# Moving the first half's combine into the second half's routed-expert phase, with new staging buffers, banks and DMA schedule

A Trainium2 kernel in raw Bass for eight cores, reviewed for correctness before it was run.

## The reference

~~~python
import numpy as np
import jax
import jax.numpy as jnp
def _softmax(x, axis=-1):
    return jax.nn.softmax(x, axis=axis)
def _gelu(x):
    return jax.nn.gelu(x, approximate=True)
def _silu(x):
    return jax.nn.silu(x)
def _sigmoid(x):
    return jax.nn.sigmoid(x)
def _layernorm(x, axis=-1, eps=1e-5):
    m = jnp.mean(x, axis=axis, keepdims=True)
    v = jnp.var(x, axis=axis, keepdims=True)
    return (x - m) / jnp.sqrt(v + eps)
def _scatter_add(tgt, idx, src, axis=0):
    return tgt.at[idx].add(src)
def _segment_sum(src, seg, n):
    return jax.ops.segment_sum(src, seg, n)
kernel_name = 'mk_sandwich_d1_jaxref_1024_5518d8'
def setup_inputs(seed: int = 0):
    np.random.seed(seed)
    _w = jnp.asarray
    def _L0_attn_setup():
        import jax, jax.numpy as jnp
        from jax import lax
        import numpy as np
        D_MODEL = 1024
        D_STATE = 16
        D_CONV = 4
        EXPAND = 2
        D_INNER = EXPAND * D_MODEL
        B, L = (2, 2048)
        key = jax.random.key(seed)
        ks = jax.random.split(key, 8)
        s = 0.02
        x = jax.random.normal(ks[0], (B, L, D_MODEL), dtype=jnp.float32)
        in_proj_w = jax.random.normal(ks[1], (D_MODEL, 2 * D_INNER), dtype=jnp.float32) * s
        conv_w = jax.random.normal(ks[2], (D_INNER, 1, D_CONV), dtype=jnp.float32) * 0.2
        conv_b = jax.random.normal(ks[3], (D_INNER,), dtype=jnp.float32) * 0.02
        x_proj_w = jax.random.normal(ks[4], (D_INNER, 2 * D_STATE + 1), dtype=jnp.float32) * s
        dt_w = jax.random.normal(ks[5], (D_INNER,), dtype=jnp.float32) * 0.1
        dt_b = jnp.full((D_INNER,), -2.0, dtype=jnp.float32)
        A_log = jnp.log(jnp.broadcast_to(jnp.arange(1, D_STATE + 1, dtype=jnp.float32), (D_INNER, D_STATE)))
        Dp = jnp.ones((D_INNER,), dtype=jnp.float32)
        out_proj_w = jax.random.normal(ks[6], (D_INNER, D_MODEL), dtype=jnp.float32) * s
        return {'x': x, 'in_proj_w': in_proj_w, 'conv_w': conv_w, 'conv_b': conv_b, 'x_proj_w': x_proj_w, 'dt_w': dt_w, 'dt_b': dt_b, 'A_log': A_log, 'D': Dp, 'out_proj_w': out_proj_w}
    _L0_attn_in = _L0_attn_setup()
    def _L0_ffn_setup():
        import jax, jax.numpy as jnp
        import numpy as np
        B, L, D = (2, 2048, 1024)
        E = 15
        H = D * 1
        K = 3
        T = 1.0
        key = jax.random.key(seed)
        ks = jax.random.split(key, 12)
        s = 0.02
        return {'x': jax.random.normal(ks[0], (B, L, D), dtype=jnp.float32), 'router_W': jax.random.normal(ks[1], (D, E), dtype=jnp.float32) * s, 'router_b': jnp.zeros((E,), dtype=jnp.float32), 'sW1': jax.random.normal(ks[2], (D, H), dtype=jnp.float32) * s, 'sb1': jnp.zeros((H,), dtype=jnp.float32), 'sW2': jax.random.normal(ks[3], (H, D), dtype=jnp.float32) * s, 'sb2': jnp.zeros((D,), dtype=jnp.float32), 'eW1': jax.random.normal(ks[4], (E, D, H), dtype=jnp.float32) * s, 'eb1': jnp.zeros((E, H), dtype=jnp.float32), 'eW2': jax.random.normal(ks[5], (E, H, D), dtype=jnp.float32) * s, 'eb2': jnp.zeros((E, D), dtype=jnp.float32)}
    _L0_ffn_in = _L0_ffn_setup()
    _d = {
        "L0_attn_x": _L0_attn_in["x"],
        "L0_attn_in_proj_w": _L0_attn_in["in_proj_w"],
        "L0_attn_conv_w": _L0_attn_in["conv_w"],
        "L0_attn_conv_b": _L0_attn_in["conv_b"],
        "L0_attn_x_proj_w": _L0_attn_in["x_proj_w"],
        "L0_attn_dt_w": _L0_attn_in["dt_w"],
        "L0_attn_dt_b": _L0_attn_in["dt_b"],
        "L0_attn_A_log": _L0_attn_in["A_log"],
        "L0_attn_D": _L0_attn_in["D"],
        "L0_attn_out_proj_w": _L0_attn_in["out_proj_w"],
        "L0_ffn_router_W": _L0_ffn_in["router_W"],
        "L0_ffn_router_b": _L0_ffn_in["router_b"],
        "L0_ffn_sW1": _L0_ffn_in["sW1"],
        "L0_ffn_sb1": _L0_ffn_in["sb1"],
        "L0_ffn_sW2": _L0_ffn_in["sW2"],
        "L0_ffn_sb2": _L0_ffn_in["sb2"],
        "L0_ffn_eW1": _L0_ffn_in["eW1"],
        "L0_ffn_eb1": _L0_ffn_in["eb1"],
        "L0_ffn_eW2": _L0_ffn_in["eW2"],
        "L0_ffn_eb2": _L0_ffn_in["eb2"],
    }
    _x0 = _d["L0_attn_x"]
    _d["L0_attn_x"] = jax.random.normal(jax.random.fold_in(jax.random.key(seed), 1), (8, 2048, 1024), dtype=_x0.dtype)
    del _x0
    return _d
def reference(L0_attn_x, L0_attn_in_proj_w, L0_attn_conv_w, L0_attn_conv_b, L0_attn_x_proj_w, L0_attn_dt_w, L0_attn_dt_b, L0_attn_A_log, L0_attn_D, L0_attn_out_proj_w, L0_ffn_router_W, L0_ffn_router_b, L0_ffn_sW1, L0_ffn_sb1, L0_ffn_sW2, L0_ffn_sb2, L0_ffn_eW1, L0_ffn_eb1, L0_ffn_eW2, L0_ffn_eb2):
    def _L0_attn_ref(x, in_proj_w, conv_w, conv_b, x_proj_w, dt_w, dt_b, A_log, D, out_proj_w):
        import jax, jax.numpy as jnp
        from jax import lax
        import numpy as np
        D_MODEL = 1024
        D_STATE = 16
        D_CONV = 4
        EXPAND = 2
        D_INNER = EXPAND * D_MODEL
        B, L = (2, 2048)
        b, l, _ = x.shape
        d_inner, d_state = A_log.shape
        d_conv = conv_w.shape[-1]
        xz = jnp.einsum('bld,de->ble', x, in_proj_w)
        x_, z = jnp.split(xz, 2, axis=-1)
        xc = jnp.transpose(x_, (0, 2, 1))
        xc = lax.conv_general_dilated(xc, conv_w, window_strides=(1,), padding=[(d_conv - 1, 0)], feature_group_count=d_inner, dimension_numbers=('NCH', 'OIH', 'NCH'))
        xc = xc + conv_b[None, :, None]
        x_ = jax.nn.silu(jnp.transpose(xc, (0, 2, 1)))
        bcd = jnp.einsum('ble,ep->blp', x_, x_proj_w)
        Bm = bcd[..., :d_state]
        C = bcd[..., d_state:2 * d_state]
        dt = jax.nn.softplus(bcd[..., -1:] * dt_w + dt_b)
        A = -jnp.exp(A_log)
        dA = jnp.exp(dt[..., None] * A)
        dBx = (dt * x_)[..., None] * Bm[:, :, None, :]
        def step(h, inp):
            dA_t, dBx_t, C_t = inp
            h = dA_t * h + dBx_t
            y_t = jnp.einsum('bdn,bn->bd', h, C_t)
            return (h, y_t)
        h0 = jnp.zeros((b, d_inner, d_state), dtype=x.dtype)
        xs = (jnp.swapaxes(dA, 0, 1), jnp.swapaxes(dBx, 0, 1), jnp.swapaxes(C, 0, 1))
        _, ys = lax.scan(step, h0, xs)
        y = jnp.swapaxes(ys, 0, 1) + x_ * D
        y = y * jax.nn.silu(z)
        return jnp.einsum('ble,ed->bld', y, out_proj_w)
    def _L0_ffn_ref(x, router_W, router_b, sW1, sb1, sW2, sb2, eW1, eb1, eW2, eb2):
        import jax, jax.numpy as jnp
        import numpy as np
        B, L, D = (2, 2048, 1024)
        E = 15
        H = D * 1
        K = 3
        T = 1.0
        b, l, d = x.shape
        n = b * l
        xt = x.reshape(n, d)
        shared = jax.nn.relu(xt @ sW1 + sb1) @ sW2 + sb2
        logits = xt @ router_W + router_b
        probs = jax.nn.softmax(logits / T, axis=-1)
        top_p, top_i = jax.lax.top_k(probs, K)
        cw = jnp.zeros((n, E), dtype=probs.dtype)
        cw = cw.at[jnp.arange(n)[:, None], top_i].set(top_p)
        h = jax.nn.relu(jnp.einsum('nd,edh->neh', xt, eW1) + eb1)
        ye = jnp.einsum('neh,ehd->ned', h, eW2) + eb2
        routed = jnp.einsum('ned,ne->nd', ye, cw)
        return (shared + routed).reshape(b, l, d)
    x = L0_attn_x
    x = x + _layernorm(_L0_attn_ref(_layernorm(x, axis=-1), L0_attn_in_proj_w, L0_attn_conv_w, L0_attn_conv_b, L0_attn_x_proj_w, L0_attn_dt_w, L0_attn_dt_b, L0_attn_A_log, L0_attn_D, L0_attn_out_proj_w), axis=-1)
    x = x + _layernorm(_L0_ffn_ref(_layernorm(x, axis=-1), L0_ffn_router_W, L0_ffn_router_b, L0_ffn_sW1, L0_ffn_sb1, L0_ffn_sW2, L0_ffn_sb2, L0_ffn_eW1, L0_ffn_eb1, L0_ffn_eW2, L0_ffn_eb2), axis=-1)
    return x
~~~

## The kernel before

This version passed the check below.

Parts that the change does not touch are left out, as marked.

~~~python
import contextlib
import numpy as np
import concourse.bass as bass
import concourse.mybir as mybir
from concourse.bass_utils import run_bass_kernel_spmd
F32 = mybir.dt.float32
F16 = mybir.dt.float16
BF16 = mybir.dt.bfloat16
I32 = mybir.dt.int32
U32 = mybir.dt.uint32
AL = mybir.AluOpType
ACT = mybir.ActivationFunctionType
AX = mybir.AxisListType
D = 1024
DI = 2048
L = 2048
NS = 16
NE = 15
NG = 16
T = 512
NQ = L // T
NB = L // 128
EPS = 1e-5
XR = 20
HB = 8
NSU = 4
NU = NSU + NE
CAP = 256
NRT = 2 * NE
SHARED = NE * CAP
LAST = 256
KC = {}
NCW = 0
# ... lines 34 to 37 left out
NFW = 728 + 3 * NRT + 6 * HB
# ... lines 39 to 45 left out
class Unit:
    def __init__(self, half, expert, part, buf, lead):
        self.half, self.expert, self.part, self.buf, self.lead = half, expert, part, buf, lead
        self.routed = expert < NE
        self.at = {}
def make_units():
    out, pieces = [], []
    def run(members, slots):
        first = len(out)
        for n, (half, expert, part, buf) in enumerate(members):
# ... lines 56 to 68 left out
        return step + 1
    def each(start, *counts):
        n = 0
        while True:
            step = start + n
            for _ in range(counts[n % len(counts)] if step < LAST + 9 else 1):
                yield step
            n = n + 1 if not LAST - 1 <= step < LAST + 8 else LAST + 9 - start
    for q in range(2):
        run([(0, 15, 2 * q, 0)], each(64 * q + 82, 2))
        run([(0, 15, 2 * q + 1, 0)], each(64 * q + 90, 1))
    run([(0, e, 0, 0) for e in range(3)], each(128 + 43, 1, 2))
    run([(1, 15, 0, 0)], each(192 + 13, 2))
    run([(1, 15, 1, 0)], each(192 + 17, 2))
    s = run([(0, e, 0, 0) for e in range(3, NE)], each(192 + 21, 3))
    s = run([(1, 15, 2, 1)], each(max(s, LAST + 9), 1))
    s = run([(1, 15, 3, 1)], each(s, 1))
    run([(1, (NE - 1 + n) % NE, 0, (0, 2, 1, 3)[n % 4]) for n in range(NE)], each(s + 8, 1))
    return out, pieces
UNITS, PIECES = make_units()
END1 = PIECES[-1][0]
def before(i):
    for k in range(i - 1, -1, -1):
        if UNITS[k].buf == UNITS[i].buf:
            return k
    return -1
def loads(i):
    return before(i) < 0 or UNITS[before(i)].expert != UNITS[i].expert
def shared(n):
    return [i for i, u in enumerate(UNITS) if not u.routed and 4 * u.half + u.part == n][0]
def routed_before(i):
    return max([k for k in range(i) if UNITS[k].routed], default=-1)
def early(i):
    return UNITS[i].at[("w1", 0)] < LAST
S14 = shared(6)
E0 = [i for i, u in enumerate(UNITS) if u.half == 1 and u.routed][0]
def comb_steps():
    out = {}
    for b in range(8):
        out[(0, b)] = UNITS[E0].at[("mT", 0)] - 8 + b
        out[(1, b)] = END1 + 5 + b
    return out
def make_plan():
    p = Plan()
    for tb in range(4):
        p.put(p.act, -1, "norm1", 0, tb)
        p.put(p.pe, -1, "lnT", 0, tb)
        p.put(p.act, -1, "ev_lnT", 0, tb)
    p.put(p.dve, -1, "diags")
    p.put(p.act, -1, "consts")
    for g in range(NG + 1):
        if g < NG:
            p.put(p.pe, -1, "xin", 0, g)
            p.put(p.act, -1, "ev_xin", 0, g)
        if g >= 1:
# ... lines 124 to 232 left out
F_KINDS = ("lnT", "xin", "conv", "zin", "xproj", "op", "x3T", "cwT")
T_KINDS = ("logit", "rank", "mT")
# ... lines 235 to 275 left out
def build_program():
# ... lines 277 to 280 left out
    def din(name, shape, dt=F32):
        return nc.dram_tensor(name, list(shape), dt, kind="ExternalInput").ap()
    def dscr(name, shape, dt):
        return nc.dram_tensor(name, list(shape), dt, kind="Internal").ap()
# ... lines 285 to 296 left out
    out_t = nc.dram_tensor("out", [L, D], F32, kind="ExternalOutput").ap()
# ... lines 298 to 309 left out
    with st:
        def sb(name, shape, dt=F32):
            return st.enter_context(nc.sbuf_tensor(name, list(shape), dt))
        def sem(name):
            return st.enter_context(nc.semaphore(name))
# ... lines 315 to 403 left out
        FB = [st.enter_context(nc.psum_tensor("ps_f%d" % i, [128, 512], F32)) for i in range(2)]
        YB = st.enter_context(nc.psum_tensor("ps_y", [128, 512], F32))
        TBK = st.enter_context(nc.psum_tensor("ps_t", [128, 512], F32))
        AB = [st.enter_context(nc.psum_tensor("ps_a%d" % i, [128, 512], F32)) for i in range(2)]
        CB = [st.enter_context(nc.psum_tensor("ps_c%d" % i, [128, 512], F32)) for i in range(2)]
# ... lines 409 to 434 left out
        block = st.enter_context(nc.Block())
        def wbuf(buf, m, piece):
            w = ((wa[:, 0, :], wa[:, 1, :]), (w_late[:, 0, :], w_late[:, 1, :]), (w_xr, w_wr), (w_zr, w_ab))[buf][m]
            return w[:, piece * 4096:(piece + 1) * 4096]
# ... lines 439 to 446 left out
        def xg(a):
            return xgu[:, a, :]
        def x3r(n):
            if n < 7:
                return x3t
            return hv[:].rearrange("p n t -> p (n t)")[:, 0:2048].bitcast(BF16).rearrange("p (k n) -> p k n", k=8)
        def usl(q, tb):
            if q < NQ - 1:
                return xgu[:, tb, :]
            return xlnT[:, 2 * tb:2 * tb + 2, :].rearrange("p a n -> p (a n)")
        def cT(h):
            room = (dg, upre)[h]
            return room[0:16].rearrange("p a n -> p (a n)")[:, 0:1024].bitcast(BF16).rearrange("p (b n) -> p b n", b=HB)
        def xc(h, b):
            if h == 0:
                return (ds[:, 0:D], ds[:, D:2 * D], zr[:, 16:20, :].rearrange("p a n -> p (a n)").bitcast(F32),
                        xr[:, 16:20, :].rearrange("p a n -> p (a n)").bitcast(F32))[b % 4]
            return (w_zr, w_ab)[b // 4][:, 2048 * (b % 4):2048 * (b % 4 + 1)].bitcast(F32)
        def cg(h, b):
            if h == 0:
                if b % 4 >= 2:
                    return w_zr[:, (b % 4 - 2) * 4096:(b % 4 - 1) * 4096]
                return (av, bv)[b % 4].rearrange("p a n t -> p (a n t)")[:, 0:4096].bitcast(BF16)
            return (wa[:, 0, :], wa[:, 1, :], w_xr, w_wr)[b // 2][:, (b % 2) * 4096:(b % 2 + 1) * 4096]
        def banks(h, b):
            return (FB, CB, AB)[b % 3]
        def fbk(task):
            return FB[od.f[task] % 2]
        XT_IX = {key: n for n, key in enumerate(od.xt)}
        XL_IX = {key: n for n, key in enumerate(od.xl)}
        X3_VAL, X2_VAL = {}, {}
        count = [0, 0]
        for n, key in enumerate(od.xl):
            count[n % 2] += key[0] == "l2"
            X3_VAL[key] = 16 * count[n % 2]
        count = [0, 0]
        for n, key in enumerate(od.xt):
            count[n % 2] += key[0] == "l2"
            X2_VAL[key] = 16 * count[n % 2]
        def last_of(ring, slot, q):
            return [k_ for m, k_ in enumerate(ring) if m % 2 == slot and k_[0] == "l2" and k_[1] <= q][-1]
# ... lines 488 to 498 left out
        def sp_prog(sy):
# ... lines 500 to 512 left out
            def load_unit(n):
                u = od.units[n]
                prev = od.units[n - 2]
                sy.wait_ge(p_f, od.f[od.unit_end[prev]] + 1)
                if prev[0] == "w" and prev[1] == 0:
                    sy.wait_ge(d_ws[n % 2], 16 * ((n - 2) // 2 + 1))
# ... lines 519 to 528 left out
            def load_dg(n):
                q, g = n // 16 + 1, n % 16
                if n >= 2:
                    sy.wait_ge(p_f, od.f[("conv", (n - 2) // 16 + 1, (n - 2) % 16)] + 1)
                sy.wait_ge(d_dgs[g % 6], 16 * (g // 6 + 1))
                sy.dma_start(dg[:, n % 2, :], scr_dg[g][:, 0:512]).then_inc(d_dg[n % 2], 16)
            def load_dd(s_):
                if s_ >= 2:
                    sy.wait_ge(p_y, 4 * (s_ - 2) + 1)
                sy.wait_ge(d_dgs[s_ % 16 % 6], 16 * (s_ % 16 // 6 + 1))
                sy.dma_start(dd[:, s_ % 2, :], scr_dg[s_ % 16][:, 512:640]).then_inc(d_dd[s_ % 2], 16)
            def store_bc(q):
                sy.wait_ge(a_bc, q + 1)
                sy.dma_start(scr_dt[q:q + 1, :], bcd[32:33, :]).then_inc(d_bcs, 16)
                sy.wait_ge(a_fev, od.f[("xproj", q)] + 1)
                sy.dma_start(scr_bc[q], bch[:]).then_inc(d_bcs, 16)
                sy.wait_ge(d_bcs, 32 * (q + 1))
# ... lines 546 to 560 left out
            def store_x2(q, tb):
                n = XT_IX[("l2", q, tb)]
                sy.wait_ge(v_x2, 4 * q + tb + 1)
                blk = 4 * q + tb
                sy.dma_start(scr_x2[blk * 128:(blk + 1) * 128, :], xt[:, n % 2, :]).then_inc(d_x2s[n % 2], 16)
# ... lines 566 to 570 left out
            def load_o3(u):
                g = (3, 11)[u]
                sy.wait_ge(p_y, 4 * (48 + g) + 1)
                sy.wait_ge(v_wdt, 48 + g + 1)
                sy.wait_ge(d_wo, 64)
                sy.dma_start(w_o3[:, u, :], scr_out[1, u]).then_inc(d_wo3[u], 16)
            def load_e(i, m, piece):
                x, k = UNITS[i], before(i)
                if k >= 0:
                    if m == 0:
                        sy.wait_ge(p_w1, 4 * k + 2 + 2 * piece)
                    else:
                        sy.wait_ge(p_c, 4 * k + 2 + 2 * piece)
                    if x.buf == 0 and early(k):
                        sy.wait_ge(d_ep[2 * m + piece], 16 * LOAD_IX[k])
                elif x.buf == 1:
                    sy.wait_ge(v_hc, LAST)
                else:
                    sy.wait_ge(p_y, LAST)
                    sy.wait_ge(p_f, od.f[("op", NQ - 1, 1, 3)] + 1)
                    if x.buf == 3:
                        sy.wait_ge(p_cb, 8)
                if x.routed:
                    sy.wait_ge(d_ce[1], 16 * 30)
                else:
                    sy.wait_ge(d_ce[0], 32)
                sy.dma_start(wbuf(x.buf, m, piece), scr_e[x.expert, m, piece]).then_inc(e_done(i, m, piece), 16)
            def store_cw(h):
                sy.wait_ge(v_cwf, 2 * h + 2)
                sy.dma_start(scr_cw[h], pr[:].rearrange("p b e -> p (b e)")).then_inc(d_cw, 16)
            def load_xc(h, b):
                for slot in range(2):
                    sy.wait_ge(d_x2s[slot], X2_VAL[last_of(od.xt, slot, 2 * h + 1)])
                if h == 0:
                    if b < 2:
                        sy.wait_ge(p_y, LAST)
                        sy.wait_ge(v_wdt, LAST // 4)
                    elif b < 4:
                        sy.wait_ge(p_y, LAST)
                        sy.wait_ge(p_f, od.f[("op", NQ - 1, 1, 3)] + 1)
                    else:
                        sy.wait_ge(d_xc[b - 4], 48)
                else:
                    last = max(i for i, u in enumerate(UNITS) if u.buf == 3)
                    if b < 4:
                        sy.wait_ge(p_w1, 4 * last + 2 * (b // 2) + 2)
                    else:
                        sy.wait_ge(p_c, 4 * last + 2 * (b // 2 - 2) + 2)
                blk = 8 * h + b
                sy.dma_start(xc(h, b), scr_x2[blk * 128:(blk + 1) * 128, :]).then_inc(d_xc[b], 16)
            def load_cg(h, b):
                if h == 0:
                    if b < 2:
                        sy.wait_ge(p_y, LAST)
                    elif b < 4:
                        sy.wait_ge(p_f, od.f[("op", NQ - 1, 1, 3)] + 1)
                    else:
                        sy.wait_ge(p_cb, b - 3)
                done = 1 + max(i for i, u in enumerate(UNITS) if u.half == h)
                for rw in range(2):
                    sy.wait_ge(d_ys[rw], 16 * done)
                if h == 1:
                    sy.wait_ge(p_c, 4 * done)
                sy.dma_start(cg(h, b), scr_y[h].rearrange("(t k) n -> t (k n)", k=4)[128 * b:128 * (b + 1), :]
                             ).then_inc(d_xc[b], 16)
            def store_out(h, b):
                blk = 8 * h + b
                sy.wait_ge(v_out, blk + 1)
                sy.dma_start(out_t[blk * 128:(blk + 1) * 128, :], xc(h, b)).then_inc(d_xc[b], 16)
            sy.dma_start(kc[:], pk_c).then_inc(d_c, 16)
            load_xt(0)
            load_xt(1)
            sy.dma_start(km[:], pk_m).then_inc(d_m, 16)
# ... lines 644 to 742 left out
            for b in range(8):
                sy.wait_ge(d_xc[b], 96)
            slow_sp(sy)
        def pool_prog(g):
            def load_first(n):
                if n >= 2:
                    g.wait_ge(p_f, od.f[od.unit_end[od.units[n - 2]]] + 1)
                    g.wait_ge(d_ws[n % 2], 16 * ((n - 2) // 2 + 1))
                g.dma_start(wr[:, n % 2, :], w_in[od.units[n][2]]).then_inc(d_wf[n % 2], 16)
            def gather(i, a):
                x = UNITS[i]
                k = routed_before(i)
                if k >= 0:
                    g.wait_ge(p_t, od.t[("mT", k, a)] + 1)
                g.wait_ge(v_x2, u_read(i))
                for slot in range(2):
                    g.wait_ge(d_x3s[slot], X3_VAL[last_of(od.xl, slot, 2 * x.half + 1)])
# ... lines 760 to 775 left out
            def load_e(i, m, piece):
# ... lines 777 to 784 left out
                else:
                    g.wait_ge(d_ce[0], 32)
                g.dma_start(wbuf(x.buf, m, piece), scr_e[x.expert, m, piece]).then_inc(e_done(i, m, piece), 16)
            def store_y(i, rw):
                x = UNITS[i]
                g.wait_ge(a_cev, 4 * i + 2 + rw + 1)
                if x.routed:
                    g.indirect_dma_start(scr_y[x.half], bass.IndirectOffsetOnAxis(sinfo[:, x.half, 2 * x.expert + rw, 2:3], 0),
# ... lines 793 to 832 left out
        def dve_prog(v):
            cnt = [0]
            def chain(inst):
                inst.then_inc(v_chain, 1)
                cnt[0] += 1
                v.wait_ge(v_chain, cnt[0])
            def stats(src, mv, done):
                v.bn_stats(bst[:, 0, :], src[:, 0:512])
                chain(v.bn_stats(bst[:, 1, :], src[:, 512:1024]))
                chain(v.bn_aggr(mv[:, 0:2], bst[:]))
                v.tensor_scalar(mv[:, 2:3], mv[:, 0:1], -1.0, None, AL.mult).then_inc(done, 1)
            def st2(q, tb):
                v.wait_ge(a_fev, od.f[("op", q, 1, tb)] + 1)
                stats(usl(q, tb), mv2[:, tb, :], v_s2)
            def x2(q, tb):
# ... lines 848 to 850 left out
                if q < NQ - 1:
                    if n >= 2:
                        v.wait_ge(a_n3, n - 1)
                    v.scalar_tensor_tensor(xt[:, x_n % 2, :], usl(q, tb), mv2[:, tb, 3:4], xt[:, x_n % 2, :],
                                           AL.mult, AL.add, accum_out=mv3[:, n % 2, 0:1]).then_inc(v_x2, 1)
                    return
                v.scalar_tensor_tensor(xt[:, x_n % 2, :], usl(q, tb), mv2[:, tb, 3:4], xt[:, x_n % 2, :],
                                       AL.mult, AL.add).then_inc(v_x2, 1)
                if q == NQ - 1:
                    v.wait_ge(v_x2, n + 1)
                    if tb == 0:
                        v.wait_ge(a_n3, n - 1)
# ... lines 863 to 865 left out
            def st4(h, b):
                n = 8 * h + b
                v.wait_ge(p_cb, n + 1)
                ps = banks(h, b)
                v.bn_stats(bst[:, 0, :], ps[0][:])
# ... lines 871 to 873 left out
            def fin(h, b):
                n = 8 * h + b
                v.wait_ge(a_n4, n + 1)
                for dh in range(2):
                    out = xc(h, b)[:, dh * 512:(dh + 1) * 512]
                    inst = v.scalar_tensor_tensor(out, banks(h, b)[dh][:], mv4[:, n % 2, 3:4], out, AL.mult, AL.add)
                inst.then_inc(v_out, 1)
            def r_max(q):
                bs = slice(4 * (q % 2), 4 * (q % 2) + 4)
# ... lines 883 to 1019 left out
        def act_prog(s):
# ... lines 1021 to 1113 left out
            def ev_conv(q, g):
                wait_f(("conv", q, g))
                if 16 * q + g >= XR:
                    s_ = 16 * q + g - XR
                    s.wait_ge(v_wdt, s_ + 1)
                    s.wait_ge(p_y, 4 * s_ + 1)
                s.activation(xr[:, xs(q, g), :], fbk(("conv", q, g))[:], ACT.Identity,
                             bias=k_conv_b[:, g:g + 1]).then_inc(a_fev, 1)
            def silux(q, b):
                s.wait_ge(a_fev, od.f[("conv", q, 4 * b + 3)] + 1)
                sl = xs(q, 4 * b)
                s.activation(xr[:, sl:sl + 4, :], xr[:, sl:sl + 4, :], ACT.Silu).then_inc(a_sx, 1)
            def ev_zin(q, g):
                wait_f(("zin", q, g))
                if (q, g) == (0, 8):
                    for m in range(6):
                        s.wait_ge(d_dgs[m], 16 * len(range(m, NG, 6)))
                s.copy(zr[:, xs(q, g), :], fbk(("zin", q, g))[:]).then_inc(a_fev, 1)
            def siluz(q, b):
                s.wait_ge(a_fev, od.f[("zin", q, 4 * b + 3)] + 1)
                sl = xs(q, 4 * b)
                s.activation(zr[:, sl:sl + 4, :], zr[:, sl:sl + 4, :], ACT.Silu).then_inc(a_sz, 1)
            def ev_xproj(q):
                wait_f(("xproj", q))
                if q >= 1:
                    s.wait_ge(d_bcs, 32 * q)
                s.copy(bcd[32:33, :], fbk(("xproj", q))[32:33, :]).then_inc(a_bc, 1)
                s.copy(bch[:], fbk(("xproj", q))[0:32, :]).then_inc(a_fev, 1)
            def ev_op(q, half, tb):
                task = ("op", q, half, tb)
                wait_f(task)
                if half == 0 and tb == 0:
# ... lines 1146 to 1149 left out
                    else:
                        s.wait_ge(a_fev, od.f[("zin", q, NG - 1)] + 1)
                dst = usl(q, tb)[:, half * 512:(half + 1) * 512]
                if q == NQ - 1:
                    s.copy(dst, fbk(task)[:]).then_inc(a_fev, 1)
                    return
                chain(s.activation(dst, fbk(task)[:], ACT.Square, scale=1.0 / 32, accum_out=mv2[:, tb, 6 + half:7 + half]))
                s.activation(dst, fbk(task)[:], ACT.Identity, accum_out=mv2[:, tb, 4 + half:5 + half]).then_inc(a_fev, 1)
            def ev_x3T(q, tb):
                task = ("x3T", q, tb)
                wait_f(task)
                n = 2 * q + tb // 2
                if n == 7:
                    s.wait_ge(v_hcp, LAST)
                    s.wait_ge(v_hc, LAST)
                elif n >= 1:
                    pq, ptb = (q, 1) if tb >= 2 else (q - 1, 3)
                    s.wait_ge(p_t, od.t[("logit", pq, ptb)] + 1)
                    s.wait_ge(p_w1, 4 * shared(n - 1) + 4)
                s.copy(x3r(n)[:, :, (tb % 2) * 128:(tb % 2 + 1) * 128],
                       fbk(task)[:].bitcast(BF16).rearrange("p (k n) -> p k n", k=8)).then_inc(a_fev, 1)
            def ev_logit(q, tb):
                s.wait_ge(p_t, od.t[("logit", q, tb)] + 1)
# ... lines 1173 to 1186 left out
            def ev_cwT(h):
                wait_f(("cwT", h))
                s.copy(cT(h), fbk(("cwT", h))[0:16, :].bitcast(BF16).rearrange("p (b n) -> p b n", b=HB)
                       ).then_inc(a_fev, 1)
            def ev_mT(i, a):
                s.wait_ge(p_t, od.t[("mT", i, a)] + 1)
                if i >= 1:
                    s.wait_ge(p_w1, 4 * i)
                s.wait_ge(v_x2, u_read(i))
                s.copy(xgT[:, :, a * 128:(a + 1) * 128],
                       TBK[:].bitcast(BF16).rearrange("p (k n) -> p k n", k=8)).then_inc(a_tev, 1)
            def relu(i, c):
# ... lines 1199 to 1202 left out
                for hb in (2 * c, 2 * c + 1):
                    inst = s.activation(hT[:, hb, :], AB[c % 2][:, (hb % 2) * 256:(hb % 2 + 1) * 256], ACT.Relu,
                                        bias=b1[:, UNITS[i].expert, hb:hb + 1])
                inst.then_inc(a_relu, 1)
            def ev_w2(i, dh, rw):
                x = UNITS[i]
# ... lines 1209 to 1213 left out
                scale = sinfo[:, x.half, 2 * x.expert + rw, 1:2].bitcast(F32) if x.routed else 1.0
                s.activation(ysc[:, rw, dh * 512:(dh + 1) * 512], CB[rw][:], ACT.Identity, scale=scale).then_inc(a_cev, 1)
            def dtexp(step):
                s_, j = step // 4, step % 4
                q, g = s_ // 16, s_ % 16
                if j == 0:
                    if g == 0:
                        s.wait_ge(d_dtr, 16 * (q + 1))
                    if s_ >= 2:
                        s.wait_ge(v_wdt, s_ - 1)
                        s.wait_ge(a_a, 4 * (s_ - 1))
                    if g == NG - 1 and q < NQ - 1:
# ... lines 1226 to 1298 left out
        def pe_prog(t):
            def f_free(task):
                f = od.f[task]
                if f >= 2:
                    t.wait_ge(a_fev, f - 1)
                return FB[f % 2]
            def t_free(task):
# ... lines 1306 to 1315 left out
            def lnT(q, tb):
# ... lines 1317 to 1319 left out
                for k in range(8):
                    inst = t.transpose(ps[:].bitcast(BF16)[:, k * 128:(k + 1) * 128],
                                       xl[:, n % 2, k * 128:(k + 1) * 128], k_eye)
                inst.then_inc(p_f, 1)
            def proj(task, q, mg, m):
                ps = f_free(task)
# ... lines 1326 to 1330 left out
                w = w.rearrange("p (m k c) -> p m k c", m=4, k=8)
                t.wait_ge(a_fev, od.f[("lnT", q, 3)] + 1)
                for k in range(8):
                    inst = t.matmul(ps[:], w[:, m, k, :], xlnT[:, k, :], start=(k == 0), stop=(k == 7))
                inst.then_inc(p_f, 1)
            def conv(q, g):
                n = 16 * q + g
# ... lines 1338 to 1341 left out
                else:
                    t.wait_ge(d_dg[n % 2], 16 * (n // 2 - 7))
                    w = dg[:, n % 2, :]
                t.wait_ge(a_fev, od.f[("xin", q, g)] + 1)
                for k in range(4):
                    inst = t.matmul(ps[:], w[:, k * 128:(k + 1) * 128], upre[:, n % 2, k:k + T],
                                    start=(k == 0), stop=(k == 3))
                inst.then_inc(p_f, 1)
            def xproj(q):
                ps = f_free(("xproj", q))
                if q == 0:
                    t.wait_ge(k_cpy, 1)
                for g in range(NG):
                    if g % 4 == 0:
                        t.wait_ge(a_sx, 4 * q + g // 4 + 1)
                    inst = t.matmul(ps[0:33, :], k_xp[:, g, :], xr[:, xs(q, g), :], start=(g == 0), stop=(g == NG - 1))
                inst.then_inc(p_f, 1)
            def op(q, half, tb):
                ps = f_free(("op", q, half, tb))
# ... lines 1361 to 1367 left out
                for g in range(NG):
                    inst = t.matmul(ps[:], zr[:, xs(q, g), tb * 128:(tb + 1) * 128], w[g // 8][:, g % 8, :],
                                    start=(g == 0), stop=(g == NG - 1))
                inst.then_inc(p_f, 1)
            def x3T(q, tb):
                ps = f_free(("x3T", q, tb))
                n = XL_IX[("l2", q, tb)]
                t.wait_ge(a_n3, 4 * q + tb + 1)
                for k in range(8):
                    inst = t.transpose(ps[:].bitcast(BF16)[:, k * 128:(k + 1) * 128],
                                       xl[:, n % 2, k * 128:(k + 1) * 128], k_eye)
                inst.then_inc(p_f, 1)
            def logit(q, tb):
                t_free(("logit", q, tb))
                t.wait_ge(a_fev, od.f[("x3T", q, tb)] + 1)
                for k in range(8):
                    t.matmul(TBK[:, 0:NE], x3r(2 * q + tb // 2)[:, k, (tb % 2) * 128:(tb % 2 + 1) * 128], k_rw[:, k, :],
                             start=(k == 0), stop=False)
                t.matmul(TBK[:, 0:NE], k_one[0:1, :], k_rb[0:1, :], start=False, stop=True).then_inc(p_t, 1)
            def rank(q):
                t_free(("rank", q))
                t.wait_ge(v_msk, q + 1)
                for b in range(4 * (q % 2), 4 * (q % 2) + 4):
                    for a in range(b):
                        t.matmul(TBK[:, b * 16:b * 16 + NE], k_one, mk[:, a, :], start=(a == 0), stop=False)
                    inst = t.matmul(TBK[:, b * 16:b * 16 + NE], k_low, mk[:, b, :], start=(b == 0), stop=True)
                if q % 2 == 1:
                    for b in range(HB):
                        inst = t.matmul(TBK[:, 128:128 + NE], k_one, mk[:, b, :], start=(b == 0), stop=(b == HB - 1))
                inst.then_inc(p_t, 1)
            def cw_T(h):
                ps = f_free(("cwT", h))
                t.wait_ge(v_cw, 2 * h + 2)
                if h == 1:
                    t.wait_ge(v_out, 8)
                for b in range(HB):
                    inst = t.transpose(ps[0:16, :].bitcast(BF16)[:, b * 128:(b + 1) * 128], cwm[:, h, b, :], k_eye)
                inst.then_inc(p_f, 1)
            def ysum(step):
                s_, j = step // 4, step % 4
                q, g = s_ // 16, s_ % 16
                if j == 0:
                    if s_ >= 1:
                        t.wait_ge(v_yf, s_)
                    t.wait_ge(d_dd[s_ % 2], 16 * (s_ // 2 + 1))
                    t.matmul(YB[:], dd[:, s_ % 2, :], xr[:, xs(q, g), :], start=True, stop=False)
                t.wait_ge(v_hc, step + 1)
                for n in range(4):
                    inst = t.matmul(YB[:], k_eyh, bv[:, step % 2, n, 2:T + 2], start=False, stop=(j == 3 and n == 3))
                inst.then_inc(p_y, 1)
            def mT(i, a):
                t_free(("mT", i, a))
                t.wait_ge(d_xg[a], 16 * RT_IX[i])
                for k in range(8):
                    inst = t.transpose(TBK[:].bitcast(BF16)[:, k * 128:(k + 1) * 128],
                                       xg(a)[:, k * 128:(k + 1) * 128], k_eye)
                inst.then_inc(p_t, 1)
            def w1(i, c):
                x = UNITS[i]
                if c % 2 == 0 and LOAD_IX[i]:
                    t.wait_ge(e_done(i, 0, c // 2), 16 * LOAD_IX[i])
                if i == E0 and c == 0:
                    t.wait_ge(v_out, 8)
                if c == 0 and x.routed:
                    t.wait_ge(a_tev, od.t[("mT", i, 1)] + 1)
                elif c == 0:
                    n = 4 * x.half + x.part
                    t.wait_ge(a_fev, od.f[("x3T", n // 2, 2 * (n % 2) + 1)] + 1)
                rows = xgT if x.routed else x3r(4 * x.half + x.part)
                if 4 * i + c >= 2:
                    t.wait_ge(a_relu, 4 * i + c - 1)
                w = wbuf(x.buf, 0, c // 2).rearrange("p (k n) -> p k n", k=8)
                for hb in (2 * c, 2 * c + 1):
                    for k in range(8):
                        inst = t.matmul(AB[c % 2][:, (hb % 2) * 256:(hb % 2 + 1) * 256],
                                        w[:, k, (hb % 4) * 128:(hb % 4 + 1) * 128], rows[:, k, :],
                                        start=(k == 0), stop=(k == 7))
                inst.then_inc(p_w1, 1)
            def w2(i, dh, rw):
                buf = UNITS[i].buf
                if rw == 0 and LOAD_IX[i]:
                    t.wait_ge(e_done(i, 1, dh), 16 * LOAD_IX[i])
                if dh == 0 and rw == 0:
                    t.wait_ge(a_relu, 4 * i + 4)
                n = 4 * i + 2 * dh + rw
                if n >= 2:
                    t.wait_ge(a_cev, n - 1)
                w = wbuf(buf, 1, dh).rearrange("p (k n) -> p k n", k=8)
                for k in range(8):
                    inst = t.matmul(CB[rw][:], hT[:, k, rw * 128:(rw + 1) * 128], w[:, k, :],
                                    start=(k == 0), stop=(k == 7))
                inst.then_inc(p_c, 1)
            def comb(h, b):
                ps = banks(h, b)
                done = E0 if h == 0 else len(UNITS)
                if b >= 3:
                    t.wait_ge(v_out, 8 * h + b - 2)
                elif ps is CB:
                    t.wait_ge(a_cev, 4 * done)
                elif ps is AB:
                    t.wait_ge(a_relu, 4 * done)
                elif h == 0:
                    t.wait_ge(a_fev, od.f[("x3T", NQ - 1, 3)] + 1)
                t.wait_ge(d_xc[b], 48 * h + 32)
                t.wait_ge(a_fev, od.f[("cwT", h)] + 1)
                for dh in range(2):
                    for k in range(4):
                        t.matmul(ps[dh][:], k_eye, cg(h, b)[:, k * D + dh * 512:k * D + (dh + 1) * 512], start=(k == 0), stop=False)
                    inst = t.matmul(ps[dh][:], cT(h)[:, b, :], k_b2[:, dh * 512:(dh + 1) * 512], start=False, stop=True)
                inst.then_inc(p_cb, 1)
            t.wait_ge(d_m, 16)
            for step in steps:
                if 1 <= step <= LAST:
                    ysum(step - 1)
                for task in plan.pe.get(step, []):
                    kind, arg = task[0], task[1:]
                    if kind == "lnT":
                        lnT(*arg)
# ... lines 1486 to 1549 left out
        def slow_pe(t):
# ... lines 1551 to 1553 left out
            with t.If_ne(flag, 0):
                t.wait_ge(v_out, 16)
                for q in range(NQ):
                    t.wait_ge(z_x, 64 * (q + 1))
# ... lines 1558 to 1590 left out
        def slow_act(s):
# ... lines 1592 to 1594 left out
            with s.If_ne(flag, 0):
                for q in range(NQ):
# ... lines 1597 to 1602 left out
                    for e in range(16):
# ... lines 1604 to 1606 left out
                        for hb in range(8):
                            s.wait_ge(z_h, 8 * n + hb + 1)
                            s.activation(z_hT[:, hb, :], AB[hb % 2][:], ACT.Relu, bias=b1[:, e, hb:hb + 1]).then_inc(z_r, 1)
                    for tb in range(4):
                        n = 4 * q + tb
# ... lines 1612 to 1623 left out
        def slow_dve(v):
# ... lines 1625 to 1631 left out
            with v.If_ne(flag, 0):
                for q in range(NQ):
                    v.wait_ge(z_cw, 16 * (q // 2 + 1))
                    for e in range(16):
                        for tb in range(4):
                            for dh in range(2):
# ... lines 1638 to 1643 left out
                                if e == 0:
                                    v.tensor_scalar(acc, CB[dh][:], cw, None, AL.mult).then_inc(z_a, 1)
                                else:
                                    v.scalar_tensor_tensor(acc, CB[dh][:], cw, acc, AL.mult, AL.add).then_inc(z_a, 1)
                    v.wait_ge(z_a, 128 * (q + 1))
                    for tb in range(4):
# ... lines 1650 to 1659 left out
                                               AL.mult, AL.add).then_inc(z_f, 1)
        MOE_AT = {}
        def put_moe(step, *task):
            MOE_AT.setdefault(step, []).append(task)
        for i, u in enumerate(UNITS):
            if loads(i) and not early(i):
                k = before(i)
                op_end = od.step[("op", NQ - 1, 1, 3)] + 1
                for m in range(2):
                    for piece in range(2):
                        if k >= 0:
                            at = UNITS[k].at[("w1", 2 * piece + 1) if m == 0 else ("w2", piece, 1)] + 1
                        elif u.buf == 1:
                            at = LAST + 1
                        else:
                            at = op_end if u.buf != 3 else comb_steps()[(0, 7)] + 1
                        if i == E0:
                            at = UNITS[S14].at[("w1", 0)] + 3
                        elif i == E0 + 1:
                            at = UNITS[S14].at[("w1", 0)] + 4
                        put_moe(at, "load", i, m, piece)
        for h in range(2):
            put_moe([s_ for s_ in plan.pool for t_ in plan.pool[s_] if t_ == ("scatter", 2 * h + 1, 0)][0], "cw", h)
        for tb in range(2, 4):
            put_moe(UNITS[S14].at[("w1", 0)] + tb - 1, "x3", NQ - 1, tb)
        last_z = [u for u in UNITS if u.buf == 3][-1]
        for (h, b), s_ in comb_steps().items():
            soon = LAST + 2 if b < 2 else UNITS[S14].at[("w1", 0)] if b < 4 else comb_steps()[(h, b - 4)] + 4
            put_moe(soon if h == 0 else last_z.at[("w2", 1, 1)] + 2, "xc", h, b)
            put_moe(soon if h == 0 else END1 + 3, "cg", h, b)
            put_moe(s_ + 3, "out", h, b)
        for step_ in MOE_AT:
            MOE_AT[step_].sort(key=lambda k_: k_[0] == "load")
        block.sync(sp_prog)
        block.gpsimd(pool_prog)
        block.scalar(act_prog)
        block.vector(dve_prog)
        block.tensor(pe_prog)
    return nc
def _layout_inputs(inputs):
    import ml_dtypes
    a = {k: np.asarray(v) for k, v in inputs.items()}
    c = np.ascontiguousarray
    g = {}
    g["w_in"] = c(a["L0_attn_in_proj_w"].reshape(8, 128, 8, 4, 128).transpose(2, 1, 3, 0, 4).reshape(8, 128, 4096))
    g["w_out"] = c(a["L0_attn_out_proj_w"].reshape(2, 8, 128, 2, 512).transpose(3, 0, 2, 1, 4).reshape(2, 2, 128, 4096))
    fields = {
# ... lines 1707 to 1711 left out
        "io_e": np.tile(np.arange(NE, dtype=np.float32), (128, 1)),
        "io_s": np.tile(CAP * np.arange(NE, dtype=np.float32), (128, 1)),
        "over": SHARED + np.arange(3 * HB * 128, dtype=np.float32).reshape(3 * HB, 128).T,
        "cst": np.tile(np.array([[EPS, 1.0, -0.5, 0.0]], np.float32), (128, 1)),
# ... lines 1716 to 1763 left out
~~~

## The change

The eight combine blocks of half 0 used to run in a gap before the second half's routed units. They now start at unit E0+9 and run one every six steps, so the gap shrinks and the buf 3 weights can be loaded early. Half 0 is staged through two rotating slots: `zr`/`xr` rows 16:20 for the residual, and `xlnT`/`ds` for the gathered expert outputs. Only the FB banks are used, so AB and CB stay free for the expert matmuls. The waits and the half 1 preload steps are adjusted to match.

~~~diff
--- before.py
+++ after.py
@@ -82,9 +82,9 @@
     run([(1, 15, 1, 0)], each(192 + 17, 2))
     s = run([(0, e, 0, 0) for e in range(3, NE)], each(192 + 21, 3))
     s = run([(1, 15, 2, 1)], each(max(s, LAST + 9), 1))
     s = run([(1, 15, 3, 1)], each(s, 1))
-    run([(1, (NE - 1 + n) % NE, 0, (0, 2, 1, 3)[n % 4]) for n in range(NE)], each(s + 8, 1))
+    run([(1, (NE - 1 + n) % NE, 0, (0, 2, 1, 3)[n % 4]) for n in range(NE)], each(s + 6, 1))
     return out, pieces
 UNITS, PIECES = make_units()
 END1 = PIECES[-1][0]
 def before(i):
@@ -104,9 +104,9 @@
 E0 = [i for i, u in enumerate(UNITS) if u.half == 1 and u.routed][0]
 def comb_steps():
     out = {}
     for b in range(8):
-        out[(0, b)] = UNITS[E0].at[("mT", 0)] - 8 + b
+        out[(0, b)] = UNITS[E0 + 9].at[("w1", 0)] + 6 * b
         out[(1, b)] = END1 + 5 + b
     return out
 def make_plan():
     p = Plan()
@@ -458,19 +458,16 @@
             room = (dg, upre)[h]
             return room[0:16].rearrange("p a n -> p (a n)")[:, 0:1024].bitcast(BF16).rearrange("p (b n) -> p b n", b=HB)
         def xc(h, b):
             if h == 0:
-                return (ds[:, 0:D], ds[:, D:2 * D], zr[:, 16:20, :].rearrange("p a n -> p (a n)").bitcast(F32),
-                        xr[:, 16:20, :].rearrange("p a n -> p (a n)").bitcast(F32))[b % 4]
+                return (zr, xr)[b % 2][:, 16:20, :].rearrange("p a n -> p (a n)").bitcast(F32)
             return (w_zr, w_ab)[b // 4][:, 2048 * (b % 4):2048 * (b % 4 + 1)].bitcast(F32)
         def cg(h, b):
             if h == 0:
-                if b % 4 >= 2:
-                    return w_zr[:, (b % 4 - 2) * 4096:(b % 4 - 1) * 4096]
-                return (av, bv)[b % 4].rearrange("p a n t -> p (a n t)")[:, 0:4096].bitcast(BF16)
+                return xlnT[:].rearrange("p a n -> p (a n)") if b % 2 == 0 else ds[:].bitcast(BF16)
             return (wa[:, 0, :], wa[:, 1, :], w_xr, w_wr)[b // 2][:, (b % 2) * 4096:(b % 2 + 1) * 4096]
         def banks(h, b):
-            return (FB, CB, AB)[b % 3]
+            return FB if h == 0 else (FB, CB, AB)[b % 3]
         def fbk(task):
             return FB[od.f[task] % 2]
         XT_IX = {key: n for n, key in enumerate(od.xt)}
         XL_IX = {key: n for n, key in enumerate(od.xl)}
@@ -587,10 +584,8 @@
                     sy.wait_ge(v_hc, LAST)
                 else:
                     sy.wait_ge(p_y, LAST)
                     sy.wait_ge(p_f, od.f[("op", NQ - 1, 1, 3)] + 1)
-                    if x.buf == 3:
-                        sy.wait_ge(p_cb, 8)
                 if x.routed:
                     sy.wait_ge(d_ce[1], 16 * 30)
                 else:
                     sy.wait_ge(d_ce[0], 32)
@@ -603,14 +598,11 @@
                     sy.wait_ge(d_x2s[slot], X2_VAL[last_of(od.xt, slot, 2 * h + 1)])
                 if h == 0:
                     if b < 2:
                         sy.wait_ge(p_y, LAST)
-                        sy.wait_ge(v_wdt, LAST // 4)
-                    elif b < 4:
-                        sy.wait_ge(p_y, LAST)
                         sy.wait_ge(p_f, od.f[("op", NQ - 1, 1, 3)] + 1)
                     else:
-                        sy.wait_ge(d_xc[b - 4], 48)
+                        sy.wait_ge(d_xc[b - 2], 48)
                 else:
                     last = max(i for i, u in enumerate(UNITS) if u.buf == 3)
                     if b < 4:
                         sy.wait_ge(p_w1, 4 * last + 2 * (b // 2) + 2)
@@ -619,14 +611,15 @@
                 blk = 8 * h + b
                 sy.dma_start(xc(h, b), scr_x2[blk * 128:(blk + 1) * 128, :]).then_inc(d_xc[b], 16)
             def load_cg(h, b):
                 if h == 0:
-                    if b < 2:
+                    if b == 0:
+                        sy.wait_ge(v_x2, 4 * NQ)
+                    elif b == 1:
                         sy.wait_ge(p_y, LAST)
-                    elif b < 4:
-                        sy.wait_ge(p_f, od.f[("op", NQ - 1, 1, 3)] + 1)
+                        sy.wait_ge(v_wdt, LAST // 4)
                     else:
-                        sy.wait_ge(p_cb, b - 3)
+                        sy.wait_ge(p_cb, b - 1)
                 done = 1 + max(i for i, u in enumerate(UNITS) if u.half == h)
                 for rw in range(2):
                     sy.wait_ge(d_ys[rw], 16 * done)
                 if h == 1:
@@ -1397,10 +1390,8 @@
                 inst.then_inc(p_t, 1)
             def cw_T(h):
                 ps = f_free(("cwT", h))
                 t.wait_ge(v_cw, 2 * h + 2)
-                if h == 1:
-                    t.wait_ge(v_out, 8)
                 for b in range(HB):
                     inst = t.transpose(ps[0:16, :].bitcast(BF16)[:, b * 128:(b + 1) * 128], cwm[:, h, b, :], k_eye)
                 inst.then_inc(p_f, 1)
             def ysum(step):
@@ -1425,10 +1416,8 @@
             def w1(i, c):
                 x = UNITS[i]
                 if c % 2 == 0 and LOAD_IX[i]:
                     t.wait_ge(e_done(i, 0, c // 2), 16 * LOAD_IX[i])
-                if i == E0 and c == 0:
-                    t.wait_ge(v_out, 8)
                 if c == 0 and x.routed:
                     t.wait_ge(a_tev, od.t[("mT", i, 1)] + 1)
                 elif c == 0:
                     n = 4 * x.half + x.part
@@ -1458,17 +1447,21 @@
                                     start=(k == 0), stop=(k == 7))
                 inst.then_inc(p_c, 1)
             def comb(h, b):
                 ps = banks(h, b)
-                done = E0 if h == 0 else len(UNITS)
-                if b >= 3:
-                    t.wait_ge(v_out, 8 * h + b - 2)
+                if h == 0:
+                    if b == 0:
+                        t.wait_ge(a_fev, od.f[("cwT", 1)] + 1)
+                    else:
+                        t.wait_ge(v_out, b)
+                elif b >= 3:
+                    t.wait_ge(v_out, 8 + b - 2)
                 elif ps is CB:
-                    t.wait_ge(a_cev, 4 * done)
+                    t.wait_ge(a_cev, 4 * len(UNITS))
                 elif ps is AB:
-                    t.wait_ge(a_relu, 4 * done)
-                elif h == 0:
-                    t.wait_ge(a_fev, od.f[("x3T", NQ - 1, 3)] + 1)
+                    t.wait_ge(a_relu, 4 * len(UNITS))
+                else:
+                    t.wait_ge(v_out, 8)
                 t.wait_ge(d_xc[b], 48 * h + 32)
                 t.wait_ge(a_fev, od.f[("cwT", h)] + 1)
                 for dh in range(2):
                     for k in range(4):
@@ -1671,22 +1664,24 @@
                             at = UNITS[k].at[("w1", 2 * piece + 1) if m == 0 else ("w2", piece, 1)] + 1
                         elif u.buf == 1:
                             at = LAST + 1
                         else:
-                            at = op_end if u.buf != 3 else comb_steps()[(0, 7)] + 1
+                            at = op_end
                         if i == E0:
                             at = UNITS[S14].at[("w1", 0)] + 3
                         elif i == E0 + 1:
                             at = UNITS[S14].at[("w1", 0)] + 4
+                        elif i == E0 + 3:
+                            at = UNITS[S14].at[("w1", 0)] + 5
                         put_moe(at, "load", i, m, piece)
         for h in range(2):
             put_moe([s_ for s_ in plan.pool for t_ in plan.pool[s_] if t_ == ("scatter", 2 * h + 1, 0)][0], "cw", h)
         for tb in range(2, 4):
             put_moe(UNITS[S14].at[("w1", 0)] + tb - 1, "x3", NQ - 1, tb)
         last_z = [u for u in UNITS if u.buf == 3][-1]
         for (h, b), s_ in comb_steps().items():
-            soon = LAST + 2 if b < 2 else UNITS[S14].at[("w1", 0)] if b < 4 else comb_steps()[(h, b - 4)] + 4
-            put_moe(soon if h == 0 else last_z.at[("w2", 1, 1)] + 2, "xc", h, b)
+            soon = s_ - 10 if b < 2 else s_ - 5
+            put_moe(soon if h == 0 else max(last_z.at[("w2", 1, 1)] + 2, comb_steps()[(0, b)] + 4), "xc", h, b)
             put_moe(soon if h == 0 else END1 + 3, "cg", h, b)
             put_moe(s_ + 3, "out", h, b)
         for step_ in MOE_AT:
             MOE_AT[step_].sort(key=lambda k_: k_[0] == "load")
~~~

## The check

The check is the build for the chip, then a run in the instruction-level simulator with its race detector on. The run must end, and the outputs must be finite and agree with the reference within bounds. The ways it can end:

A. it passes
B. a data race: two accesses to the same memory (SBUF, PSUM or DRAM) that nothing orders, a PSUM bank conflict among them
C. a semaphore race: a wait that different increments can meet, or an increment or clear that is not ordered with a wait and can change what the wait sees
D. deadlock or hang: instructions wait on each other for ever, whether the build finds the cycle, the simulator stops, or the run times out
E. NaN or inf turns up in an output or on the way
F. wrong values: finite, but they differ from the reference by more than the check allows
G. a read of memory that was never written or still holds another tile's data, or an access out of bounds
H. the build refuses the kernel: no space, an operand or instruction that the hardware rules do not allow, or a check of the builder such as low-precision accumulation
I. the chip stops the program with an error

## The review, before the run

**PSUM.** `comb(0,b)` now uses only FB.
- Block 0 waits for `a_fev` of `cwT(1)`. Since `a_fev` counts evictions in order, both FB banks are empty, provided `cwT(1)` is the last F task.
- Later blocks wait `v_out >= b`, which is the previous block's `fin`.
- `comb(1,0)` waits `v_out >= 8`. Blocks 1 and 2 wait on all CB and AB evictions.
- Dropping the `v_out` wait in `w1` is therefore sound.
- The reversed order needs `cwT(1)` ahead of `comb(0,0)` in PE order. That plan line is not shown, so a deadlock risk remains.

**Staging memory.**
- `xlnT`: the last visible reader is `x2(3,3)`, covered by `v_x2 >= 4 * NQ`. Safe.
- `ds`: keeps its old waits, `p_y` LAST and `v_wdt` LAST//4. Safe.
- `cg` reuse: `p_cb >= b - 1` means `comb(0,b-2)` has finished reading. Safe.
- `zr`/`xr` rows 16:20: the first use keeps the old `p_y` and `op` waits. Safe.
- Buf 3: `cg` no longer lives in `w_zr` or `av`/`bv`, so dropping `p_cb >= 8` is consistent. `p_y` and `p_f` cover the scan and `op` readers.

**Other counts.** The `d_ys` wait is passed while half 1 stores continue. If ACT waits for each store before refilling `ysc` (those lines are not shown), the increments are serial. PE's `d_xc[b] >= 48*h+32` equals the total of everything issued so far, so it is unambiguous. The out, xc and cg steps for half 0 form no cycle.

**Least trusted: `d_xc` shared by both halves.** In half 0, `d_xc[b]` receives 16 each from xc, cg and out. Reuse of an xc slot depends on `sy.wait_ge(d_xc[b - 2], 48)`. That proves out(0,b-2) is complete only if nothing else can add the third 16. Formerly every half 1 load came after all half 0 traffic. Now they interleave.

Let W be the step of `UNITS[E0 + 9].at[("w1", 0)]`. On SP:
- out(0,b) is at W+6b+3.
- xc(0,b), for b >= 2, is at W+6b-5.
- xc(1,b) is at max(Z, W+6b+4), where Z is two steps after the last buf 3 unit's final w2.

The last buf 3 unit is n = 11, so E0+11. Eight pieces per unit gives Z = W+25, and ten gives Z = W+31. The spacing of 6*8 = 48 steps over six units suggests eight.

Take slot 5. Out(0,5) is issued at W+33 and xc(1,5) at W+34. Then xc(0,7) at W+37 waits `d_xc[5] >= 48`. The semaphore holds 32, and two DMAs of 16 are in flight. Either one, or a mixture of their per-engine increments, can reach 48.

`load_xc(1, b)` waits only on `d_x2s` and on `p_w1` or `p_c`. It never waits for `d_xc[b] >= 48`. Sharing the SP queue gives no completion order: the Trainium skill's DMA page says completion is not FIFO per issuing engine and warns against two in-flight DMAs on one semaphore.

Slot 4 has the same fault: xc(1,4), at W+28 or at W+31 but inserted first, precedes the xc(0,6) wait at W+31. With Z = W+25, slot 3 does too. Both tasks fall on that step, and (1,3) is inserted before (0,5).

`max(..., comb_steps()[(0, b)] + 4)` only issues xc(1,b) after out(0,b). It does not put xc(1,b) after the wait made two blocks later. Avoiding the clash for slot 5 would need Z beyond W+37.

The wait is meant to keep xc(0,7) from overwriting `xr[:, 16:20]` while out(0,5) still reads it. A detector would meet the ambiguous wait first. Waiting `d_xc[b] >= 48` in `load_xc(1, b)`, or separate semaphores per half, would close it.

**Numerics.** Same products and accumulation order; only banks and buffers change. Shapes fit: 4096 bf16 for cg, 1024 fp32 for xc.

Chances: A 11%, B 11%, C 62%, D 11%, E 1%, F 1%, G 2%, H 1%, I 0%.
Forecast: C.

## The result

The version failed with a semaphore race.

~~~text
SemaphoreRace: SP (I-1055) waits for semaphore $178 d_xc4 >= 48, which can be met by SP (I-1032) (incremented it to 48) and also by SP (I-1052) (incremented it to 64): on hardware the wait may pass after either.
~~~

## The repair

A later version passed the same check. Against the failing version:

~~~diff
--- before.py
+++ after.py
@@ -1674,19 +1674,19 @@
                             at = UNITS[S14].at[("w1", 0)] + 5
                         put_moe(at, "load", i, m, piece)
         for h in range(2):
             put_moe([s_ for s_ in plan.pool for t_ in plan.pool[s_] if t_ == ("scatter", 2 * h + 1, 0)][0], "cw", h)
         for tb in range(2, 4):
             put_moe(UNITS[S14].at[("w1", 0)] + tb - 1, "x3", NQ - 1, tb)
         last_z = [u for u in UNITS if u.buf == 3][-1]
         for (h, b), s_ in comb_steps().items():
             soon = s_ - 10 if b < 2 else s_ - 5
-            put_moe(soon if h == 0 else max(last_z.at[("w2", 1, 1)] + 2, comb_steps()[(0, b)] + 4), "xc", h, b)
+            put_moe(soon if h == 0 else max(last_z.at[("w2", 1, 1)] + 2, comb_steps()[(0, min(b + 2, 7))] + 4), "xc", h, b)
             put_moe(soon if h == 0 else END1 + 3, "cg", h, b)
             put_moe(s_ + 3, "out", h, b)
         for step_ in MOE_AT:
             MOE_AT[step_].sort(key=lambda k_: k_[0] == "load")
         block.sync(sp_prog)
         block.gpsimd(pool_prog)
         block.scalar(act_prog)
         block.vector(dve_prog)
         block.tensor(pe_prog)
~~~

## Why

**The waiter.** Half 0's residual blocks rotate through two slots. `xc(0, b)` is `(zr, xr)[b % 2][:, 16:20, :]`, so block 6 loads into the `zr` rows that block 4 used. `load_xc(0, 6)` guards this with `sy.wait_ge(d_xc[b - 2], 48)`, that is, `d_xc[4] >= 48`.

**The increments of `d_xc[4]`.** Half 0 gives it three: the residual load, the `cg` load and `store_out(0, 4)`. The store is the third. It waits on `v_out`, which needs `comb(0, 4)`, and that needs the count at 32. So 48 is meant to say "the store has finished reading the slot". Half 1 uses the same semaphore, and `load_xc(1, 4)` adds the fourth increment, to 64.

**The order on SP.** Let W be the step of `UNITS[E0 + 9].at[("w1", 0)]`, and Z be `last_z.at[("w2", 1, 1)] + 2`.
- The store of (0,4) is at W+27.
- The load of (1,4) is at `max(Z, W+28)`.
- The load of (0,6) is at W+36-5 = W+31.

`load_xc(1, 4)` waits on `d_x2s` and `p_c`, never on `d_xc[4]`. If its step comes first, the store and this load can both be in flight at the wait, each adding 16 to a count of 32. Either can make 48.

**The message fits line by line.** This assumes that each wait and each DMA is one instruction. I-1032, the increment to 48, is the store of block 4. A half 1 residual load is three waits and a DMA. Loads (1,0) to (1,4) make 20 instructions, I-1033 to I-1052, so I-1052 is the DMA of (1,4). `load_xc(0, 6)` then starts with two `d_x2s` waits, and its third instruction is I-1055. On this count Z lies between W+28 and W+31.

**What the change did.** Before, the half 0 combines ended ahead of the half 1 routed units, so the half 1 loads came after every half 0 wait on `d_xc`. Moving `out[(0, b)]` to W+6b overlapped the two. The `max(..., comb_steps()[(0, b)] + 4)` put (1,b) at least one step after the store of (0,b), but the wait that reads `d_xc[b]` comes with (0,b+2).

**The repair.** Its single line puts (1,b) no earlier than `comb_steps()[(0, min(b + 2, 7))] + 4`. For b up to 5 that is W+6b+16, while the wait in `load_xc(0, b + 2)` is at W+6b+7. SP passes that wait at least nine steps before it issues the fourth increment, so only the store can supply the third 16. No `load_xc` waits at 48 on the semaphores of blocks 6 and 7. After `comb(0, b)` at 32, which the store and so the half 1 load follow, the next wait there at a higher count is `comb(1, b)` at 80, and it needs all five increments issued by then.

This cures the race, though by program order and step arithmetic rather than by a wait in `load_xc`. The repair contains no unrelated line.

**Not settled.** Slot 5 has the same shape: the load of (1,5) is at `max(Z, W+34)`, ahead of the wait at W+37. The tool printed only `d_xc4`. On the counted Z, slots 0 to 3 were clean, because the last of their waits at 48 is at W+25. Waiting for `d_xc[b] >= 48` in `load_xc(1, b)` is another candidate cure; not run.

## On a chip

Possibly: the Trainium skill's DMA page reports stale data on trn2 when two DMAs in flight shared one semaphore, and here an early pass would let `xc(0,6)` be issued while the store of block 4 is still in flight. The same page says that, within one queue of one DMA engine, a later descriptor's completion implies the earlier one has finished reading; both transfers are issued from SP, so the load may overwrite nothing that the store still reads. Whether bytes go wrong is not run.

## The review in hindsight

The review was right in letter and in cause. The deciding step was to put SP's tasks on one step axis and ask who else can supply the third 16: "That proves out(0,b-2) is complete only if nothing else can add the third 16." It also saw that "`load_xc(1, b)` waits only on `d_x2s` and on `p_w1` or `p_c`", and that the new `max` orders (1,b) after the store but not after the wait two blocks later.

It led with slot 5 but named slot 4 too, with an order of steps that the message bears out. One step was weak: "The spacing of 6*8 = 48 steps over six units suggests eight" favoured Z = W+25 and, on that Z, extended the fault to slot 3. The instruction numbers fit Z between W+28 and W+31, which leaves slot 3 clean and suits the review's other figure, W+31. The unit schedule itself is among the lines left out, so Z could not be computed there.

Its deadlock doubt about `cwT(1)` is closed by the later version, which passed with those lines unchanged.

## What to carry to other kernels

When a schedule change lets two phases overlap, list every increment of each semaphore they share and every threshold wait on it, in the issuing engine's order. For each threshold, check whether a further increment can land before the event that the threshold stands for has completed. Issuing the later DMA after the earlier one is not enough, since DMA completions are not FIFO per issuing engine; consider ordering it behind the wait itself, or giving each transfer in flight its own semaphore.
